# A change to a kernel

A Trainium2 kernel in raw Bass. Each change is traced through the code before it is run; then its result is given, and at the end why.

## The inputs

The reference program's inputs, by name, type and shape:

~~~text
x: float32 [1250, 512]
src: int32 [41250]
dst: int32 [41250]
L0_gnn_W1_l: float32 [512, 512]
L0_gnn_b1: float32 [512]
L0_gnn_W1_r: float32 [512, 512]
L0_gnn_W2_l: float32 [512, 512]
L0_gnn_b2: float32 [512]
L0_gnn_W2_r: float32 [512, 512]
L0_ffn_router_w1: float32 [128, 512]
L0_ffn_router_b1: float32 [128]
L0_ffn_router_w2: float32 [8, 128]
L0_ffn_router_b2: float32 [8]
L0_ffn_norm_s_w: float32 [512]
L0_ffn_norm_s_b: float32 [512]
L0_ffn_norm_t_w: float32 [512]
L0_ffn_norm_t_b: float32 [512]
L0_ffn_sp_in_w: float32 [4, 1536, 512]
L0_ffn_sp_in_b: float32 [4, 1536]
L0_ffn_sp_out_w: float32 [4, 512, 512]
L0_ffn_sp_out_b: float32 [4, 512]
L0_ffn_tq_w: float32 [4, 512, 512]
L0_ffn_tq_b: float32 [4, 512]
L0_ffn_tk_w: float32 [4, 512, 512]
L0_ffn_tk_b: float32 [4, 512]
L0_ffn_tv_w: float32 [4, 512, 512]
L0_ffn_tv_b: float32 [4, 512]
L0_ffn_tp_w: float32 [4, 512, 512]
L0_ffn_tp_b: float32 [4, 512]
L0_ffn_cross_in_w: float32 [1536, 512]
L0_ffn_cross_in_b: float32 [1536]
L0_ffn_cross_out_w: float32 [512, 512]
L0_ffn_cross_out_b: float32 [512]
L0_ffn_norm_mlp_w: float32 [512]
L0_ffn_norm_mlp_b: float32 [512]
L0_ffn_mlp_w1: float32 [2048, 512]
L0_ffn_mlp_b1: float32 [2048]
L0_ffn_mlp_w2: float32 [512, 2048]
L0_ffn_mlp_b2: float32 [512]
~~~

## The kernel

This version passes the check below. Parts that the changes do not touch are left out, as marked.

~~~python
from collections import namedtuple
from contextlib import ExitStack
import concourse.bass as bass
from concourse import mybir
F32 = mybir.dt.float32
F32R = mybir.dt.float32r
BF16 = mybir.dt.bfloat16
I32 = mybir.dt.int32
ALU = mybir.AluOpType
ACT = mybir.ActivationFunctionType
AX = mybir.AxisListType
ds = bass.ds
T, D, H, HD, NEXP = 1250, 512, 8, 64, 4
P = 125
NT = T // P
KC = D // 128
# ... lines 17 to 29 left out
CHUNKS = [(0, 512), (512, 512), (1024, 226)]
# ... lines 31 to 36 left out
ORDER = ["g1l", "g1r", "g2l", "g2r", "qs", "ks", "vs", "us", "qc", "qt", "kt", "vt", "ut", "kc", "vc", "uc"]
UNIT = {n: 4 * i for i, n in enumerate(ORDER)}
# ... lines 39 to 51 left out
class Chain:
    def __init__(self, eng, sem, base=0):
        self.eng, self.sem, self.base, self.n = eng, sem, base, 0
    def __call__(self, ins):
        self.n += 1
        ins.then_inc(self.sem, 1)
        self.eng.wait_ge(self.sem, self.base + self.n)
class Attn:
    def __init__(self, turn, causal):
        self.turn, self.causal = turn, causal
        self.S = NT // 2 if causal else NT
        self.N = H * self.S
        self.per = 2 * self.S
# ... lines 65 to 68 left out
        self.runs = [self.runs_of(k) for k in range(self.S)]
        self.cum = [sum(len(r) for r in self.runs[:k]) for k in range(self.S + 1)]
# ... lines 71 to 80 left out
    def parts(self, n):
        k = n % self.S
# ... lines 83 to 90 left out
    def runs_of(self, k):
        found = []
        for bank, (j0, count) in enumerate(self.spans):
            for part, (_, _, blocks, first) in enumerate(self.parts(k)):
                lo, hi = max(j0, first), min(j0 + count, first + blocks)
                if lo < hi:
                    found.append((bank, part, lo, hi))
# ... lines 98 to 102 left out
    def run(self, n, bank):
        upto = sum(1 for r in self.runs[n % self.S] if r[0] <= bank)
        return self.runs0 + n // self.S * self.cum[-1] + self.cum[n % self.S] + upto
    def group(self, m):
        return self.groups0 + m + 1
    def group_of(self, n):
        h, k = divmod(n, self.S)
        return 3 * h + k // 2 if self.causal else n // 2
    def pairs_of(self, m):
# ... lines 112 to 115 left out
        if second is not None:
            found.append((second, 252 * (2 * first + 2), 2 * second + 2))
        return found
    def chunks(self, m):
        found = []
        for at, (pair, offset, count) in enumerate(self.pairs_of(m)):
# ... lines 122 to 125 left out
    def gathered(self, n):
        if not self.causal:
            return (n - 3) // 2 if n >= 3 and n % 2 else None
        h, k = divmod(n, self.S)
# ... lines 130 to 132 left out
    def broadcast(self, n):
# ... lines 134 to 136 left out
        for j, (k, head, g) in enumerate(((18, 2, 2), (20, 3, 0), (23, 3, 2))):
# ... lines 138 to 149 left out
def gnn_ffn_program(nc, x, src, dst, weights, qkv_bias, out_bias, row_bias, ln_cols, mlp_b1,
                    router_w1, router_w2, router_b1, router_b2, out):
    with ExitStack() as ctx:
        def sb(name, shape, dt=F32):
            return ctx.enter_context(nc.sbuf_tensor(name, shape, dt))
        def sem(name):
            return ctx.enter_context(nc.semaphore(name))
        F = sb("F", [128, 22872])
        R = sb("R", [128, 22740], F32R)
        w_raw = sb("w_raw", [128, 2, 512])
        w_hi = sb("w_hi", [128, 4, 512], F32R)
        w_lo = sb("w_lo", [128, 4, 512], F32R)
# ... lines 162 to 183 left out
        def flat(a):
            return ps[:, 3 * a:3 * a + 3, :].rearrange("p a b -> p (a b)")
        def rows(a):
            return a.rearrange("p (i f) -> p i f", i=NT)
        def cols(a):
            return a.rearrange("p (k t) -> p k t", k=KC)
        AT = F[:, 0:NT * TA].rearrange("p (h d) -> p h d", h=NT)
        RW = rows(F[:, 12700:17820])
        ZT = cols(F[:, 17872:22872])
# ... lines 193 to 224 left out
        QK = F[:, 0:10000].rearrange("p (j m t) -> p j m t", j=2, m=KC)
        V = rows(F[:, 10000:15120])
        XR = cols(F[:, 10000:15000])
        PW = F[:, 15120:17872].rearrange("p (b t) -> p b t", b=2)
        PB = PW[:, :, 0:T]
        ACC = rows(F[:, 0:5120])
        XL = rows(F[:, 4880:10000])
        YL = V
# ... lines 233 to 239 left out
        X0 = (cols(R[:, 0:5000]), cols(R[:, 5000:10000]))
        X1 = (cols(R[:, 10000:15000]), cols(R[:, 15000:20000]))
# ... lines 242 to 250 left out
        K_CUTS = [slice(lo, min(lo + 314, T)) for lo in range(0, T, 314)]
# ... lines 252 to 254 left out
        def spread_views(K):
            whole = [t[0:P, 2:4, :].rearrange("p s (i d) -> p (s i) d", d=128) for t in (w_hi, w_lo)]
            if K.causal:
                rest = [t[0:P, 1, 0:256].rearrange("p (i d) -> p i d", d=128) for t in (w_hi, w_lo)]
# ... lines 259 to 264 left out
        def probs_run(K, n, p, part, lo, hi):
            m, (i, _, _, first) = K.group_of(n), K.parts(n)[part]
# ... lines 267 to 271 left out
        zt_d = nc.dram_tensor("zt_d", [128, KC, T], F32, kind="Internal").ap()
        xt_d = nc.dram_tensor("xt_d", [128, KC, T], F32, kind="Internal").ap()
        qc_d = nc.dram_tensor("qc_d", [128, KC, T], F32, kind="Internal").ap()
# ... lines 275 to 277 left out
        const_ok, small_in, w_split, w_used = (sem(n) for n in ("const_ok", "small_in", "w_split", "w_used"))
        w_in = [sem("w_in0"), sem("w_in1")]
        ln_names = "src0 src1 var std nrm tr ev lk"
        ln0, ln2, ln3 = (Sems(sem, n, ln_names) for n in ("lnx", "lnz", "lnm"))
        y_norm, y_ready = sem("y_norm"), sem("y_ready")
        x_in = [sem(f"x_in{i}") for i in range(3)]
        ln1 = Sems(sem, "h", "nrm tr ev lk")
        sp = {n: Sems(sem, "cut_" + n, names) for n, names in
              dict(x="hi lo", h="hi lo", s="val hi lo", os="hi lo", t="val hi lo st0 st1", ot="hi lo", oc="hi lo",
                   m="hi lo").items()}
        pj = {n: Sems(sem, "prod_" + n, names) for n, names in
              dict(g="ps a v", qk="a", v="ps v", u="a v t", uc="ps v", m1="a v t", m2="ps a v").items()}
        A = Sems(sem, "att", "qin0 qin1 cut scores negmax exp tr hi lo pv inv ihi ilo bc bot post norm lk")
        KS_, KT_, KC_ = Attn(0, False), Attn(1, True), Attn(2, False)
        KT_.after(KS_)
        KC_.after(KT_)
        ag = [Sems(sem, f"agg{n}", "hi lo pe cnt dv") for n in range(2)]
        e = Sems(sem, "edge", "in_ lk tr mm mmd mmi base flags ev")
        key_ready, lo_sq, lo_ready, oh_used, at_zero, at_added = (
            sem(n) for n in ("key_ready", "lo_sq", "lo_ready", "oh_used", "at_zero", "at_added"))
        far = Sems(sem, "far", "lk ready used added")
        at_done = sem("at_done")
        r = Sems(sem, "router", "in_ sums row tr col h he l i lk")
        bcol_in = [sem(f"bcol_in{i}") for i in range(4)]
        ocol_in = [sem(f"ocol_in{i}") for i in range(2)]
# ... lines 303 to 309 stand in the diff
            value = rinv.rearrange("p (b i) -> p i b", b=2)[:, i0:i1, :].unsqueeze(3).to_broadcast([P, i1 - i0, 2, HD])
            return hi, lo, value
        block = ctx.enter_context(nc.Block())
        @block.sync
        def _(eng):
            def load_units(unit, count, dram):
                for j in range(count):
                    if not isinstance(unit, int) or unit + j >= 2:
                        eng.wait_ge(w_split, 2 * (unit + j) - 2)
                    eng.dma_start(w_raw[:, j % 2, :], weights[ds(dram + j, 1), :, :].rearrange("a p c -> p (a c)")
                                  ).then_inc(w_in[j % 2], 16)
            def load_row(n, row):
# ... lines 322 to 330 left out
            def load_heads(K):
                for hp in range(H // 2):
                    for b in range(2):
                        if hp:
                            eng.wait_ge(A.scores, K.super((2 * hp + b - 1) * K.S - 1))
# ... lines 336 to 342 left out
            for n, (lo, hi) in enumerate(X_LOADS):
# ... lines 344 to 373 left out
            eng.dma_start(zt_d, ZT).then_inc(zt_st, 16)
            load_units(UNIT["ks"], 8, e_s * 16 + (S0 + 4))
            eng.wait_ge(pj["qk"].a, 8)
            eng.wait_ge(zt_st, 16)
            load_heads(KS_)
            load_units(UNIT["us"], 4, e_s * 16 + (S0 + 12))
            load_units(UNIT["qc"], 4, C0)
            eng.dma_start(bcol[:], qkv_bias[2 * NEXP, :, :]).then_inc(bcol_in[1], 16)
            load_row(3, e_t + ROWB["vt"])
            eng.wait_ge(sp["os"].lo, KC)
            eng.wait_ge(zt_st, 16)
            eng.dma_start(ZT, zt_d).then_inc(zt_in, 16)
            eng.wait_ge(pj["u"].v, 4)
# ... lines 387 to 400 stand in the diff
            load_units(UNIT["ut"], 4, e_t * 16 + (T0 + 12))
            eng.wait_ge(A.cut, 26 * H)
            eng.wait_ge(sp["t"].st0, 32)
            eng.wait_ge(sp["t"].st1, 32)
            eng.dma_start(XR, xt_d).then_inc(xr_in, 16)
            eng.dma_start(bcol[:], qkv_bias[2 * NEXP, :, :]).then_inc(bcol_in[3], 16)
            load_row(4, ROWB["vc"])
            eng.wait_ge(qc_st, 16 * 4)
            eng.dma_start(QK[:, 0, :, :], qc_d).then_inc(qc_in, 16)
            load_units(UNIT["kc"], 8, C0 + 4)
            eng.wait_ge(pj["qk"].a, 24)
# ... lines 412 to 415 left out
            eng.dma_start(XL[0:P], x1_d.rearrange("i p f -> p i f")).then_inc(ln3.src0, 16)
# ... lines 417 to 421 left out
            for i in range(NT):
                eng.wait_ge(fin, i + 1)
                eng.dma_start(out[i, :, :], ACC[0:P, i, :]).then_inc(out_st, 16)
            eng.wait_ge(out_st, 16 * NT)
        @block.gpsimd
        def _(eng):
# ... lines 428 to 443 left out
            def hi_part(to, a):
                return eng.tensor_tensor(to, a, zero[0:to.shape[0], :].to_broadcast(list(to.shape)), ALU.add)
            def cut_unit(u, s):
# ... lines 447 to 455 left out
                hi_part(w_hi[:, s, :], w_raw[:, s % 2, :]).then_inc(w_split, 1)
                eng.wait_ge(w_split, 2 * u + 1)
                eng.tensor_tensor(w_lo[:, s, :], w_raw[:, s % 2, :], w_hi[:, s, :].bitcast(F32), ALU.subtract
                                  ).then_inc(w_split, 1)
            def cut_units(unit, end):
                for u in range(unit, end):
                    cut_unit(u, u % 4)
            def spread(K, hp):
# ... lines 464 to 467 left out
                for part in range(2):
                    hi, lo, value = inverse_part(K, part)
                    eng.tensor_tensor(hi, value, zero[0:P, :].unsqueeze(2).unsqueeze(3).to_broadcast(list(hi.shape)),
                                      ALU.add).then_inc(A.ihi, 1)
                    eng.wait_ge(A.ihi, 2 * q + part + 1)
                    eng.tensor_tensor(lo, value, hi.bitcast(F32), ALU.subtract).then_inc(A.ilo, 1)
            def unit_r():
                eng.wait_ge(x1_st, 16 * NT)
                hi_part(ident_r[:, 0:P], ident[0:P, 0:P]).then_inc(unit_ok, 1)
                eng.tensor_tensor(ident_r[:, P:P + 1], zero[0:P, :], zero[0:P, :], ALU.add).then_inc(unit_ok, 1)
# ... lines 478 to 484 left out
            def residual_rows():
# ... lines 486 to 488 left out
                for i in range(NT):
                    y = YL[0:P, i, :]
                    eng.tensor_scalar(y, XL[0:P, i, :], mr1[0:P, i, 0:1], mr1[0:P, i, 1:2], ALU.subtract, ALU.mult
                                      ).then_inc(y_norm, 1)
                    eng.wait_ge(y_norm, i + 1)
                    eng.tensor_tensor(y, y, brow[0:P, :], ALU.add).then_inc(y_ready, 1)
# ... lines 495 to 498 left out
            def cut_heads(K):
                for hp in range(H // 2):
                    for b in range(2):
# ... lines 502 to 507 left out
                        for part, sl in enumerate(K_CUTS):
                            keys, top_ = KS[b][64:128, sl], KT[64:128, 0:sl.stop - sl.start]
                            eng.tensor_tensor(top_, keys.bitcast(F32), zero[64:128, :].to_broadcast(list(top_.shape)),
                                              ALU.add).then_inc(A.cut, 1)
                            eng.wait_ge(A.cut, n0 + 2 + 2 * part)
                            eng.tensor_tensor(keys, keys.bitcast(F32), top_.bitcast(F32), ALU.subtract
                                              ).then_inc(A.cut, 1)
                            eng.wait_ge(A.cut, n0 + 3 + 2 * part)
# ... lines 516 to 518 left out
                        eng.tensor_tensor(QSL[b], QSL[b].bitcast(F32), QSH[b].bitcast(F32), ALU.subtract
# ... lines 520 to 529 left out
                        eng.tensor_tensor(VS[b][:, :, 64:128], vh, VS[b][:, :, 0:64].bitcast(F32), ALU.subtract
                                          ).then_inc(A.cut, 1)
                    if hp:
                        if hp == 1:
                            eng.wait_ge(w_used, UNIT[("us", "ut", "uc")[K.turn]])
                        spread(K, hp - 1)
                u = UNIT[("us", "ut", "uc")[K.turn]]
# ... lines 537 to 544 left out
            cut_units(4, UNIT["us"])
            unit_r()
            cut_heads(KS_)
            cut_units(UNIT["us"] + ahead(KS_), UNIT["ut"])
# ... lines 549 to 552 left out
            for i in range(NT):
                tk = slice(P * i, P * i + P)
                eng.wait_ge(ln3.ev, i + 3)
                eng.tensor_tensor(X0[0][:, :, tk], ZT[:, :, tk], zero[:, :].unsqueeze(2).to_broadcast([128, KC, P]),
                                  ALU.add).then_inc(sp["m"].hi, 1)
# ... lines 558 to 561 left out
        def _(eng):
            def three(to, ah, al, bh, bl, first, last):
                eng.matmul(to, ah, bh, start=first, stop=False)
                eng.matmul(to, al, bh, start=False, stop=False)
                return eng.matmul(to, ah, bl, start=False, stop=last)
            def turn(L, b, i, source=None):
                eng.wait_ge(L.nrm, i + 1)
                eng.wait_ge(L.ev, i + 1)
                t = 2 if L is ln2 else b
                for k in range(KC):
                    a = TB[0:P, t, 128 * k:128 * k + 128] if source is None else source[:, 128 * k:128 * k + 128]
                    ins = eng.transpose(ps[:, 6 + b, P * k:P * k + P], a, ident[0:P, 0:P])
                ins.then_inc(L.tr, 1)
            def product_cols(J, unit, X, free, n0=0, k_ready=None, k0=0, last=None, rows=None):
                for m in range(4):
                    eng.wait_ge(w_split, 2 * (unit + m) + 2)
                    if not isinstance(n0, int) or n0 + m >= 2:
                        eng.wait_ge(free, n0 + m - 1)
                    if rows is not None and m < 2:
# ... lines 581 to 593 stand in the diff
                    eng.wait_ge(free, n0 + i - 1)
                tk = slice(P * i, P * i + P)
                if i == 0:
                    eng.wait_ge(w_split, 2 * (unit + k) + 2)
                    if ready is not None:
                        eng.wait_ge(ready, k0 + k + 1)
                ins = three(ps[0:P, 6 + i % 2, :], X[0][:, k, tk], X[1][:, k, tk],
                            w_hi[:, k, :], w_lo[:, k, :], k == 0, k == KC - 1)
                if i == NT - 1 and k < KC - 1:
                    ins.then_inc(w_used, 1)
                if k == KC - 1:
                    ins.then_inc(J.ps, 1)
                    if i == NT - 1:
                        eng.wait_ge(J.ps, n0 + NT)
                        eng.sem_inc(w_used, 1)
            def product_tile(J, i, unit, X, free, n0=0, ready=None, k0=0):
                for k in range(KC):
                    product_part(J, i, k, unit, X, free, n0, ready, k0)
            def product_rows(J, unit, X, free, n0=0, ready=None, k0=0, again=False, evicted=None):
                for lo, hi in BLOCKS:
                    for k in range(KC):
                        if lo == 0:
                            eng.wait_ge(w_split, 2 * (unit + k) + 2)
                            if ready is not None:
                                eng.wait_ge(ready, k0 + k + 1)
                        for i in range(lo, hi):
                            tk = slice(P * i, P * i + P)
# ... lines 621 to 624 left out
                            if k == 0 and i in (2, 5) and evicted is not None:
                                eng.wait_ge(evicted[0], evicted[1] - (1 if i == 2 else 0))
                            ins = three(ps[0:P, bank_of(i), :], X[0][:, k, tk], X[1][:, k, tk],
                                        w_hi[:, k, :], w_lo[:, k, :], k == 0, k == KC - 1)
                            if k == KC - 1:
                                ins.then_inc(J.ps, 1)
                        if hi == NT and k < KC - 1:
                            ins.then_inc(w_used, 1)
                eng.wait_ge(J.ps, n0 + NT)
# ... lines 634 to 695 left out
            def scores(K, n):
                h, k = divmod(n, K.S)
# ... lines 698 to 701 left out
                for i, first, blocks, _ in K.parts(n):
# ... lines 703 to 707 left out
                    while at < end:
# ... lines 709 to 715 left out
                        piece = flat(n % 2)[0:P, at:to]
# ... lines 717 to 719 left out
                        if diagonal:
                            d = max(at, d0)
                            col = d - d0 + 1 - odd
                            ins = eng.matmul(flat(n % 2)[0:P, d:to], ident_r[:, 0:P], mask_r[:, col:col + to - d],
# ... lines 724 to 726 left out
            def turn_probs(K, n):
                eng.wait_ge(A.exp, K.super(n))
                for bank, (j0, count) in enumerate(K.spans):
# ... lines 730 to 733 left out
            def values(K, m, lo, hi):
                h = m // K.G
                if lo == 0:
                    last = 2 * m + 1 if not K.causal else h * K.S + min(2 * (m % 3) + 1, K.S - 1)
# ... lines 738 to 740 left out
                    if K.held_by(m) is not None:
# ... lines 742 to 751 left out
            def spread_inverses(K, pair, j, bank):
                q = K.pairs0 + pair
                eng.wait_ge(A.ilo, 2 * q + (2 if j == 2 else 1))
                if K.turn == 0 and pair == 0 and j == 0:
                    eng.wait_ge(unit_ok, 2)
                for t, i in enumerate(range(4 * j, min(NT, 4 * j + 4))):
# ... lines 758 to 762 left out
            def attend(K):
                if K.causal:
                    eng.wait_ge(unit_ok, 1)
                    eng.wait_ge(mask_ok, 3)
                scores(K, 0)
                for n in range(K.N + 2):
                    h, k = divmod(n, K.S)
# ... lines 770 to 784 left out
                    if K.broadcast(n) is not None:
# ... lines 786 to 801 left out
            for g in range(NG):
                group(g)
                i, k = g // KC, g % KC
                if i < NT:
                    product_part(pj["g"], i, k, UNIT["g1l"], X0, pj["g"].v, ready=sp["x"].lo)
                elif i < 2 * NT:
                    product_part(pj["g"], i - NT, k, UNIT["g1r"], X0, pj["g"].v, n0=NT)
# ... lines 809 to 812 left out
            product_rows(pj["g"], UNIT["g2l"], X0, pj["g"].v, n0=2 * NT, ready=sp["h"].lo)
            product_rows(pj["g"], UNIT["g2r"], X0, pj["g"].v, n0=3 * NT, again=True)
# ... lines 815 to 820 left out
            for k in range(KC):
                ins = eng.matmul(ps[:, 5, k:k + 1], prow[:, 128 * k:128 * k + 128], ones[0:1, 0:1], start=True, stop=True)
            ins.then_inc(r.tr, 1)
            eng.wait_ge(r.in_, 32)
            eng.wait_ge(r.col, 1)
            for k in range(KC):
                ins = eng.matmul(ps[:, 5, 8:9], w1r[:, 128 * k:128 * k + 128], rt[:, 1 + k:2 + k],
                                 start=(k == 0), stop=(k == KC - 1))
            ins.then_inc(r.h, 1)
            eng.wait_ge(r.he, 1)
            eng.matmul(ps[0:1, 5, 16:24], rt[:, 5:6], w2r, start=True, stop=True).then_inc(r.l, 1)
            product_cols(pj["qk"], UNIT["qs"], X0, pj["qk"].a, n0=0, k_ready=sp["s"].lo)
            product_cols(pj["qk"], UNIT["ks"], X0, pj["qk"].a, n0=4)
# ... lines 834 to 841 stand in the diff
            product_rows(pj["v"], UNIT["vt"], X0, pj["v"].v, n0=1 * NT, evicted=(pj["qk"].a, 20))
            eng.wait_ge(pj["v"].v, 1 * NT + 8)
            attend(KT_)
            product_cols(pj["u"], UNIT["ut"], X1, pj["u"].v, n0=4, k_ready=sp["ot"].lo)
            product_cols(pj["qk"], UNIT["kc"], X0, pj["qk"].a, n0=20, k_ready=pj["u"].t, k0=4,
                         last=(pj["u"].v, 8))
            product_rows(pj["v"], UNIT["vc"], X0, pj["v"].v, n0=2 * NT, evicted=(pj["qk"].a, 24))
            eng.wait_ge(pj["v"].v, 2 * NT + 8)
            attend(KC_)
            for i in range(NT + 2):
                if i < NT:
                    product_tile(pj["uc"], i, UNIT["uc"], X1, pj["uc"].v, ready=sp["oc"].lo)
                if i >= 2:
# ... lines 855 to 857 left out
                    for k in range(KC):
# ... lines 859 to 861 left out
            def mlp(q):
                u = 8 * q + UNIT["mlp"]
                if isinstance(q, int):
                    eng.wait_ge(sp["m"].lo, NT)
                product_cols(pj["m1"], u, X0, pj["m1"].a, n0=4 * q,
                             rows=None if isinstance(q, int) else (pj["m2"].v, NT * q - 5, NT * q - 2))
                product_rows(pj["m2"], u + 4, X1, pj["m2"].v, n0=NT * q, ready=pj["m1"].t, k0=4 * q,
# ... lines 869 to 873 left out
        def _(eng):
# ... lines 875 to 878 left out
            def cols_out(L, b, i, func=ACT.Copy):
                eng.wait_ge(L.tr, i + 3)
                eng.activation(ZT[:, :, ds(i * P, P)],
                               ps[:, 6 + b, 0:KC * P].rearrange("p (k t) -> p k t", k=KC), func).then_inc(L.ev, 1)
            def cut_hi(S, get, X, affine):
                for k in range(KC):
                    if affine:
                        eng.wait_ge(S.val, k + 1)
                    eng.activation(X[0][:, k, :], get(k), ACT.Copy).then_inc(S.hi, 1)
            def bias_cols(J, unit, dst_, bias, scale, n0=0):
                for m in range(4):
                    eng.wait_ge(w_used, unit + m + 1)
                    eng.activation(dst_[:, m, :], flat(m % 2)[:, 0:T], ACT.Identity, bias=bias[:, m:m + 1],
                                   scale=scale).then_inc(J.a, 1)
            def attend(K):
                def exponentials(n):
# ... lines 895 to 897 left out
                    h = n // K.S
                    for part, (i, at, blocks, first) in enumerate(K.parts(n)):
                        u = NT * (h % 2) + i
                        ins = eng.activation(PW[0:P, n % 2, P * first:P * first + P * blocks],
                                             flat(n % 2)[0:P, at:at + P * blocks], ACT.Exp,
                                             bias=ngm[0:P, 2 * (n % 2) + part:2 * (n % 2) + part + 1],
                                             accum_out=rsum[:, h // 2 % 2, u:u + 1])
                    ins.then_inc(A.exp, 1)
                def probs_hi(n):
# ... lines 907 to 909 left out
                    for bank, part, lo, hi in K.runs[n % K.S]:
                        j0 = K.spans[bank][0]
                        eng.wait_ge(A.tr, K.bank(n, bank))
                        eng.activation(probs_run(K, n, 0, part, lo, hi),
                                       ps[0:P, 3 * (n % 2) + bank, P * (lo - j0):P * (hi - j0)]
                                       .rearrange("p (c t) -> p c t", c=hi - lo), ACT.Copy).then_inc(A.hi, 1)
                def bottom(m):
# ... lines 917 to 920 left out
                    eng.activation(comb[m % 2][:, 0:w], ps[64:128, pair_bank(m), 0:w], ACT.Copy).then_inc(A.bot, 1)
                exponentials(0)
                for n in range(K.N + 2):
# ... lines 924 to 927 left out
                    if K.gathered(n) is not None:
                        bottom(K.gathered(n))
                    if n == K.ends:
# ... lines 931 to 933 left out
                        for part in range(2):
                            hi, _, value = inverse_part(K, part)
                            eng.activation(hi, value, ACT.Copy).then_inc(A.ihi, 1)
            eng.wait_ge(e.tr, 1)
            for bank, t in ((4, loT), (5, keyT)):
                eng.activation(t[:, 0:EC].rearrange("p (q j) -> p j q", j=EJ),
                               ps[0:P, bank, 0:EC].rearrange("p (j q) -> p j q", j=EJ), ACT.Copy).then_inc(e.ev, 1)
# ... lines 941 to 946 left out
            cut_hi(sp["x"], lambda k: ZT[:, k, :], X0, False)
            def rows_hi(J, n0, first_i=0, end_i=NT, at=bank_of):
                for i in range(first_i, end_i):
                    eng.wait_ge(J.ps, n0 + i + 1)
                    eng.activation(Y[0][0:P, i, :], ps[0:P, at(i), :], ACT.Copy).then_inc(J.a, 1)
            def aggregate(layer):
                A, L = ag[layer], (ln1, ln2)[layer]
                def stage(i):
                    for h in range(2):
                        eng.wait_ge(A.pe, 2 * i + h + 1)
                        eng.activation(AS[0][h], AT[0:P, 5 * h:5 * h + 5, ds(i * P, P)], ACT.Copy).then_inc(A.hi, 1)
                def finish(i, b):
                    cols_out(L, b, i, ACT.Copy if layer else ACT.Relu)
# ... lines 960 to 991 left out
            eng.wait_ge(sp["x"].lo, KC)
            squares(0)
            for g in range(NG):
# ... lines 995 to 997 left out
                i = (g - KC - 1) // KC
                if g % KC == 1 and 0 <= i < NT:
# ... lines 1000 to 1004 left out
            cut_hi(sp["h"], lambda k: ZT[:, k, :], X0, False)
            rows_hi(pj["g"], 2 * NT)
            aggregate(1)
            eng.wait_ge(r.tr, 1)
            eng.wait_ge(x1_st, 16 * NT)
            eng.activation(prow, ps[0:1, 4, :], ACT.Copy, scale=1.0 / T).then_inc(r.row, 1)
            eng.wait_ge(r.tr, 2)
            eng.activation(rt[:, 1:5], ps[:, 5, 0:4], ACT.Copy).then_inc(r.col, 1)
            eng.wait_ge(small_in, 64)
            eng.wait_ge(r.h, 1)
            eng.activation(rt[:, 5:6], ps[:, 5, 8:9], ACT.Gelu, bias=rt[:, 0:1]).then_inc(r.he, 1)
            cut_hi(sp["s"], lambda k: PB[:, k % 2, :], X0, True)
            eng.wait_ge(biasq, 1)
# ... lines 1018 to 1035 stand in the diff
            bias_cols(pj["qk"], UNIT["kt"], QK[:, 1], bcol[:, 4:8], 1.0)
            attend(KT_)
            cut_out(sp["ot"], KT_)
            out_hi(pj["u"], 4)
            eng.wait_ge(bcol_in[3], 16)
            bias_cols(pj["qk"], UNIT["kc"], QK[:, 1], bcol[:, 4:8], 1.0)
            attend(KC_)
            cut_out(sp["oc"], KC_)
            for i in range(NT + 2):
                if i < NT:
                    eng.wait_ge(ln3.var, i + 1)
                    eng.activation(sd[0:P, i % 2, 0:1], mv[0:P, i % 2, 1:2], ACT.Sqrt, bias=eps_t[0:P, :]
                                   ).then_inc(ln3.std, 1)
                if i >= 2:
                    j = i - 2
                    eng.wait_ge(ln3.tr, j + 3)
                    for k in range(KC):
                        ins = eng.activation(ZT[:, k, P * j:P * j + P], ps[:, 4 + j % 2, P * k:P * k + P],
                                             ACT.Identity, bias=lncol[:, 5, k:k + 1], scale=lncol[:, 4, k:k + 1])
                    ins.then_inc(ln3.ev, 1)
            def mlp(q):
                for m in range(4):
# ... lines 1058 to 1061 left out
                    eng.activation(PB[:, m % 2, :], flat(m % 2)[:, 0:T], ACT.Gelu, bias=b1).then_inc(pj["m1"].a, 1)
# ... lines 1063 to 1066 left out
        def _(eng):
# ... lines 1068 to 1077 left out
            for j in range(2, NT):
                link(eng.scalar_tensor_tensor(out=h_f, in0=s_f, scalar=float(P * j), in1=h_f, op0=ALU.is_ge, op1=ALU.add))
            link(eng.scalar_tensor_tensor(out=l_f, in0=h_f, scalar=float(P), in1=s_f, op0=ALU.mult, op1=ALU.subtract))
            eng.scalar_tensor_tensor(out=k_f, in0=d_f, scalar=float(NT), in1=h_f, op0=ALU.mult, op1=ALU.add
                                     ).then_inc(e.mm, 1)
            d3 = d_f.rearrange("q (j p) -> q j p", j=EJ)
            link(eng.tensor_reduce(out=mm2[:, 0:3], in_=d3, op=ALU.min, axis=AX.X))
            eng.tensor_reduce(out=mm2[:, 3:6], in_=d3, op=ALU.max, axis=AX.X).then_inc(e.mm, 1)
# ... lines 1086 to 1091 left out
            for i in range(NT + 1):
                if i < NT:
                    for n, (lo, hi) in enumerate(X_LOADS):
# ... lines 1095 to 1097 left out
                if i:
# ... lines 1099 to 1101 left out
                    eng.tensor_scalar(XA[0:P, i - 1, :], XA[0:P, i - 1, :], mv[0:P, b, 0:1], sd[0:P, b, 1:2],
                                      ALU.subtract, ALU.mult).then_inc(ln0.nrm, 1)
# ... lines 1104 to 1107 left out
            link(eng.tensor_reduce(out=lowest, in_=four[:, 0, :, :], op=ALU.min, axis=AX.X))
            link(eng.tensor_reduce(out=highest, in_=four[:, 1, :, :], op=ALU.max, axis=AX.X))
            link(eng.tensor_scalar(ten, lowest, float(NT), None, ALU.mult))
            key4 = keyT.rearrange("p (g c) -> p g c", c=EG)
            link(eng.tensor_tensor(key4, key4, ten.unsqueeze(2).to_broadcast([P, NG, EG]), ALU.subtract))
# ... lines 1113 to 1117 left out
            link(eng.tensor_tensor(spans, highest[0:1, :], lowest[0:1, :], ALU.subtract))
            link(eng.tensor_reduce(out=top[:, 1:2], in_=spans, op=ALU.max, axis=AX.X))
            link(eng.tensor_tensor(above, highest[0:1, 0:NG - 8], lowest[0:1, 8:NG], ALU.is_ge))
            link(eng.tensor_reduce(out=top[:, 0:1], in_=above, op=ALU.max, axis=AX.X))
            eng.tensor_scalar(flags[:, 0:1], top[:, 0:1], 1.0, None, ALU.mult).then_inc(e.flags, 1)
            eng.tensor_scalar(flags[:, 1:2], top[:, 1:2], 1.0, None, ALU.mult).then_inc(e.flags, 1)
            def cut_lo(S, get, X):
                for k in range(KC):
                    eng.wait_ge(S.hi, k + 1)
                    eng.tensor_tensor(X[1][:, k, :], get(k), X[0][:, k, :].bitcast(F32), ALU.subtract).then_inc(S.lo, 1)
            def cut_affine(S, w, b, X, stored=False):
                for k in range(KC):
                    if k >= 2 and stored:
                        eng.wait_ge((S.st0, S.st1)[k % 2], 16)
                    if k >= 2:
                        eng.wait_ge(S.lo, k - 1)
                    eng.tensor_scalar(PB[:, k % 2, :], ZT[:, k, :], lncol[:, w, k:k + 1], lncol[:, b, k:k + 1],
                                      ALU.mult, ALU.add).then_inc(S.val, 1)
                    if k:
                        lo_affine(S, X, k - 1)
                lo_affine(S, X, KC - 1)
            def lo_affine(S, X, k):
                eng.wait_ge(S.hi, k + 1)
                eng.tensor_tensor(X[1][:, k, :], PB[:, k % 2, :], X[0][:, k, :].bitcast(F32), ALU.subtract
                                  ).then_inc(S.lo, 1)
            eng.wait_ge(ln0.ev, NT + 2)
            cut_lo(sp["x"], lambda k: ZT[:, k, :], X0)
            def rows_lo(J, a0, first_i=0, end_i=NT, at=bank_of):
                for i in range(first_i, end_i):
                    eng.wait_ge(J.a, a0 + i + 1)
                    eng.tensor_tensor(Y[1][0:P, i, :], ps[0:P, at(i), :], Y[0][0:P, i, :].bitcast(F32), ALU.subtract
                                      ).then_inc(J.v, 1)
            def row_bias(J, dst_, n0, i, at=bank_of):
                eng.wait_ge(J.ps, n0 + i + 1)
                eng.tensor_tensor(dst_[0:P, i, :], ps[0:P, at(i), :], brow[0:P, :], ALU.add).then_inc(J.v, 1)
            def rows_bias(J, dst_, n0, row):
                eng.wait_ge(row_in, 16 * row)
                for i in range(NT):
                    row_bias(J, dst_, n0, i)
                eng.wait_ge(J.v, n0 + NT)
                eng.sem_inc(row_free, 1)
            def aggregate(layer, nlo):
                A, L = ag[layer], (ln1, ln2)[layer]
                def stage_lo(i):
                    with eng.If(nlo > 0):
                        for h in range(2):
                            eng.wait_ge(A.hi, 2 * i + h + 1)
                            eng.tensor_tensor(AS[1][h], AT[0:P, 5 * h:5 * h + 5, ds(i * P, P)], AS[0][h].bitcast(F32),
                                              ALU.subtract).then_inc(A.lo, 1)
                def finish(i, b):
# ... lines 1168 to 1171 left out
                    if layer == 0:
# ... lines 1173 to 1175 left out
                        eng.scalar_tensor_tensor(out=TB[0:P, b, :], in0=ps[0:P, b, :], scalar=rc, in1=rw,
                                                 op0=ALU.mult, op1=ALU.add).then_inc(L.nrm, 1)
# ... lines 1178 to 1180 left out
                    c(eng.scalar_tensor_tensor(out=rw, in0=ps[0:P, b, :], scalar=rc, in1=rw, op0=ALU.mult, op1=ALU.add))
                    eng.sem_inc(A.dv, 1)
                    eng.wait_ge((L.src0, L.src1)[b], (i - b) * 8 + 16)
                    c(eng.tensor_tensor(rw, rw, TB[0:P, b, :], ALU.add))
# ... lines 1185 to 1190 left out
                    eng.tensor_scalar(TB[0:P, b, :], rw, mv[0:P, b, 0:1], sd[0:P, b, 1:2],
                                      ALU.subtract, ALU.mult).then_inc(ysum, 1)
# ... lines 1193 to 1198 left out
                    eng.tensor_scalar(TB[0:P, 2, :], TB[0:P, b, :], mv[0:P, b, 0:1], sd[0:P, b, 1:2],
                                      ALU.subtract, ALU.mult).then_inc(L.nrm, 1)
# ... lines 1201 to 1220 left out
            def add_group(g):
# ... lines 1222 to 1226 left out
                eng.tensor_tensor(to, ps[0:P, g % 4, 0:WK].rearrange("p (d h) -> p h d", h=NT), to, ALU.add
                                  ).then_inc(at_added, 1)
            def far_groups(extra):
# ... lines 1230 to 1232 left out
                with eng.If(extra > 0):
                    with eng.Fori(0, extra):
                        n = eng.snap(links)
                        eng.tensor_scalar(keyT, keyT, float(WK), None, ALU.subtract).then_inc(far.lk, 1)
                        eng.wait_ge(far.lk, n + 1)
                        eng.tensor_scalar(lowest, lowest, float(WD), float(T), ALU.add, ALU.min).then_inc(far.lk, 1)
# ... lines 1239 to 1242 left out
                        with eng.Fori(0, NG) as g:
                            now = eng.snap(done)
                            d0 = eng.value_load(first_d[0:1, ds(g, 1)], min_val=0, max_val=T)
                            for c in range(EG):
                                eng.tensor_scalar(oh_lo[:, 0, c, :], iota_b[:, 0:128], loT[:, ds(g * EG + c, 1)], 0.0,
                                                  ALU.add, ALU.is_equal)
# ... lines 1249 to 1253 left out
                            eng.tensor_tensor(to, ps[0:P, 0, 0:WK].rearrange("p (d h) -> p h d", h=NT), to, ALU.add
# ... lines 1255 to 1259 left out
            eng.wait_ge(sp["x"].lo, KC)
            eng.wait_ge(at_zero, 2)
            for g in range(NG + LAG):
# ... lines 1263 to 1266 left out
                i = (g - KC - 1) // KC
                if g % KC == 2 and 0 <= i < NT:
                    rows_lo(pj["g"], 0, i, i + 1, pair_bank)
                elif g % KC == 2 and NT <= i < 2 * NT:
# ... lines 1271 to 1281 left out
            cut_lo(sp["h"], lambda k: ZT[:, k, :], X0)
# ... lines 1283 to 1287 left out
            link(eng.tensor_tensor(rt[0:1, 24:32], ps[0:1, 5, 16:24], rt[0:1, 8:16], ALU.add))
            for j in range(2):
                lg = rt[0:1, 24 + 4 * j:28 + 4 * j]
                link(eng.tensor_reduce(out=rt[0:1, 32:33], in_=lg, op=ALU.max, axis=AX.X))
                link(eng.scalar_tensor_tensor(out=rt[0:1, 36:40], in0=lg, scalar=rt[0:1, 32:33], in1=rt[0:1, 16:20],
                                              op0=ALU.is_equal, op1=ALU.mult))
                link(eng.tensor_reduce(out=rt[0:1, 33:34], in_=rt[0:1, 36:40], op=ALU.max, axis=AX.X))
                eng.tensor_scalar(idx_i[0:1, j:j + 1], rt[0:1, 33:34], -1.0, 4.0, ALU.mult, ALU.add).then_inc(r.i, 1)
# ... lines 1296 to 1298 left out
            def attend(K):
                def greatest(n):
                    eng.wait_ge(A.scores, K.super(n))
                    for part, (_, at, blocks, _) in enumerate(K.parts(n)):
                        ins = eng.tensor_reduce(out=ngm[0:P, 2 * (n % 2) + part:2 * (n % 2) + part + 1],
                                                in_=flat(n % 2)[0:P, at:at + P * blocks], op=ALU.max, axis=AX.X,
                                                negate=True)
                    ins.then_inc(A.negmax, 1)
                def probs_lo(n):
                    for bank, part, lo, hi in K.runs[n % K.S]:
                        j0 = K.spans[bank][0]
                        eng.wait_ge(A.hi, K.run(n, bank))
                        eng.tensor_tensor(probs_run(K, n, 1, part, lo, hi),
                                          ps[0:P, 3 * (n % 2) + bank, P * (lo - j0):P * (hi - j0)]
                                          .rearrange("p (c t) -> p c t", c=hi - lo),
                                          probs_run(K, n, 0, part, lo, hi).bitcast(F32), ALU.subtract).then_inc(A.lo, 1)
                def output(m):
# ... lines 1316 to 1320 left out
                    for at, (pair, _, _) in enumerate(K.pairs_of(m)):
                        o = (ZT[64 * b:64 * b + 64, h // 2, 2 * P * pair:2 * P * pair + 2 * P]
# ... lines 1323 to 1326 left out
                        ins = eng.tensor_tensor(o, halves[0], halves[1], ALU.add)
# ... lines 1328 to 1334 left out
                def inverses_lo(pair):
                    for part in range(2):
                        eng.wait_ge(A.ihi, 2 * (K.pairs0 + pair) + part + 1)
                        hi, lo, value = inverse_part(K, part)
                        eng.tensor_tensor(lo, value, hi.bitcast(F32), ALU.subtract).then_inc(A.ilo, 1)
                def normalise(pair, j, bank):
# ... lines 1341 to 1344 left out
                    o = ZT[:, pair, P * i0:P * i1].rearrange("p (i t) -> p i t", t=P)
# ... lines 1346 to 1348 left out
                for n in range(K.N + 3):
                    if n + 1 < K.N:
                        greatest(n + 1)
                    if n < K.N:
                        probs_lo(n)
                    if n and K.gathered(n - 1) is not None:
                        output(K.gathered(n - 1))
                    if n == K.N or K.per < n < K.N and n % K.per == 1:
                        inverses(n // K.per - 1)
                    if K.broadcast(n) is not None:
                        pair, j, m = K.broadcast(n)
                        normalise(pair, j, pair_bank(m))
                    if n == K.ends:
# ... lines 1362 to 1368 stand in the diff
                        ins = eng.scalar_tensor_tensor(out=PB[:, m % 2, :], in0=flat(m % 2)[:, 0:T],
                                                       scalar=ocol[:, m:m + 1], in1=XR[:, m, :], op0=ALU.add, op1=ALU.add)
                    else:
# ... lines 1372 to 1378 stand in the diff
            cut_affine(sp["s"], 0, 1, X0)
            scaled_bias(1, bcol_in[0])
# ... lines 1381 to 1389 stand in the diff
            cut_affine(sp["t"], 2, 3, X0, stored=True)
            scaled_bias(3, bcol_in[2])
            rows_bias(pj["v"], V, 1 * NT, 4)
            attend(KT_)
            cut_lo(sp["ot"], lambda k: ZT[:, k, :], X1)
            eng.wait_ge(ocol_in[1], 16)
            eng.wait_ge(xr_in, 16)
            out_val(pj["u"], UNIT["ut"], 4, residual=True)
            rows_bias(pj["v"], V, 2 * NT, 5)
            attend(KC_)
            cut_lo(sp["oc"], lambda k: ZT[:, k, :], X1)
            J = pj["uc"]
            c = Chain(eng, ln3.lk)
            def attended(i):
                y = YL[0:P, i, :]
                eng.wait_ge(y_ready, i + 1)
# ... lines 1406 to 1412 stand in the diff
                eng.wait_ge(ln3.std, i + 1)
                c(eng.reciprocal(sd[0:P, b, 1:2], sd[0:P, b, 0:1]))
                eng.wait_ge(ln3.tr, i + 1)
                eng.tensor_scalar(TB[0:P, b, :], YL[0:P, i, :], mv[0:P, b, 0:1], sd[0:P, b, 1:2],
                                  ALU.subtract, ALU.mult).then_inc(ln3.nrm, 1)
            def lo_tile(i):
                tk = slice(P * i, P * i + P)
                eng.wait_ge(sp["m"].hi, i + 1)
                eng.tensor_tensor(X0[1][:, :, tk], ZT[:, :, tk], X0[0][:, :, tk].bitcast(F32), ALU.subtract
                                  ).then_inc(sp["m"].lo, 1)
            for i in range(NT + 3):
                if i < NT:
                    attended(i)
                if 1 <= i <= NT:
# ... lines 1427 to 1432 stand in the diff
            eng.wait_ge(pj["m2"].a, NT)
            def mlp(q):
                J1, J2 = pj["m1"], pj["m2"]
                for m in range(4):
                    eng.wait_ge(J1.a, 4 * q + m + 1)
                    if m == 0 and not isinstance(q, int):
                        eng.wait_ge(J2.ps, NT * q)
                    eng.tensor_scalar(X1[0][:, m, :], PB[:, m % 2, :], 1.0, None, ALU.mult).then_inc(J1.v, 1)
                    eng.wait_ge(J1.v, 4 * q + m + 1)
                    eng.tensor_tensor(X1[1][:, m, :], PB[:, m % 2, :], X1[0][:, m, :].bitcast(F32), ALU.subtract
                                      ).then_inc(J1.t, 1)
                for i in range(NT):
                    eng.wait_ge(J2.ps, NT * q + i + 1)
                    ins = eng.tensor_tensor(ACC[0:P, i, :], ps[0:P, bank_of(i), :], ACC[0:P, i, :], ALU.add)
# ... lines 1447 to 1453 left out
            for m in range(4):
                eng.wait_ge(J1.a, 4 * q + m + 1)
                eng.tensor_scalar(X1[0][:, m, :], PB[:, m % 2, :], 1.0, None, ALU.mult).then_inc(J1.v, 1)
                eng.wait_ge(J1.v, 4 * q + m + 1)
                eng.tensor_tensor(X1[1][:, m, :], PB[:, m % 2, :], X1[0][:, m, :].bitcast(F32), ALU.subtract
                                  ).then_inc(J1.t, 1)
            eng.wait_ge(J2.v, NT * q)
            for i in range(NT):
                eng.wait_ge(J2.ps, NT * q + i + 1)
                eng.tensor_tensor(ACC[0:P, i, :], ps[0:P, bank_of(i), :], ACC[0:P, i, :], ALU.add).then_inc(fin, 1)
                eng.wait_ge(fin, i + 1)
                eng.sem_inc(J2.v, 1)
def kernel(**inputs):
# ... lines 1467 to 1473 left out
    def by_blocks(w):
        return w.reshape(-1, 128, KC, 128).transpose(0, 3, 2, 1).reshape(-1, 128, 512)
# ... lines 1476 to 1492 left out
    data = {
# ... lines 1494 to 1503 left out
        "router_w1": f["router_w1"].T.reshape(KC, 128, 128).transpose(1, 0, 2).reshape(128, D),
# ... lines 1505 to 1518 left out
~~~

## The check

Each version is built for the chip and then run in the instruction-level simulator with its race detector on. The run must end, and the outputs must be finite and agree with the reference within bounds. A version can fail by a data race, a semaphore race, a deadlock, NaN or inf, wrong values, a read of memory that it has not written, or a refusal by the build. The simulator fills memory that was never written with NaN and refuses most reads of bytes that still belong to an earlier tile.

## Change 1, to the kernel above

~~~diff
--- before.py
+++ after.py
@@ -303,7 +303,7 @@
         row_in, row_free, xr_in, qc_st, qc_in, zt_in, x1_st, fin, out_st, biasq, mask_ok, ysum, zt_st, held = (
             sem(n) for n in ("row_in", "row_free", "xr_in", "qc_st", "qc_in", "zt_in", "x1_st", "fin", "out_st",
                              "biasq", "mask_ok", "ysum", "zt_st", "held"))
-        unit_ok = sem("unit_ok")
+        unit_ok, acc_ok = sem("unit_ok"), sem("acc_ok")
         def inverse_part(K, part):
             i0, i1, views = spread_views(K)[part]
             hi, lo = (v.rearrange("p i (b d) -> p i b d", b=2) for v in views)
@@ -387,14 +387,14 @@
             eng.dma_start(ocol[:], out_bias[ds(e_t + NEXP, 1), :, :].rearrange("a p c -> p (a c)")
                           ).then_inc(ocol_in[1], 16)
             load_units(UNIT["qt"], 4, e_t * 16 + T0)
+            for k in range(KC):
+                eng.wait_ge(sp["t"].val, k + 1)
+                eng.dma_start(xt_d[:, k, :], PB[:, k % 2, :]).then_inc((sp["t"].st0, sp["t"].st1)[k % 2], 16)
             for m in range(4):
                 eng.wait_ge(pj["qk"].a, 9 + m)
                 eng.dma_start(qc_d[:, m, :], QK[:, 0, m, :]).then_inc(qc_st, 16)
             eng.dma_start(bcol[:], qkv_bias[ds(e_t + NEXP, 1), :, :].rearrange("a p c -> p (a c)")
                           ).then_inc(bcol_in[2], 16)
-            for k in range(KC):
-                eng.wait_ge(sp["t"].val, k + 1)
-                eng.dma_start(xt_d[:, k, :], PB[:, k % 2, :]).then_inc((sp["t"].st0, sp["t"].st1)[k % 2], 16)
             load_units(UNIT["kt"], 8, e_t * 16 + (T0 + 4))
             eng.wait_ge(pj["qk"].a, 20)
             load_heads(KT_)
@@ -581,13 +581,19 @@
                         eng.wait_ge(rows[0], rows[1 + m])
                     if last is not None and m < 2:
                         eng.wait_ge(last[0], last[1] - 1 + m)
-                    for c, (lo, n) in enumerate(CHUNKS):
+                    def part(k, lo, n):
+                        wk = slice(128 * k, 128 * k + 128)
+                        return three(flat(m % 2)[:, lo:lo + n], w_hi[:, m, wk], w_lo[:, m, wk],
+                                     X[0][:, k, lo:lo + n], X[1][:, k, lo:lo + n], k == 0, k == KC - 1)
+                    if m == 0 and k_ready is not None:
                         for k in range(KC):
-                            if m == 0 and c == 0 and k_ready is not None:
-                                eng.wait_ge(k_ready, k0 + k + 1)
-                            wk = slice(128 * k, 128 * k + 128)
-                            ins = three(flat(m % 2)[:, lo:lo + n], w_hi[:, m, wk], w_lo[:, m, wk],
-                                        X[0][:, k, lo:lo + n], X[1][:, k, lo:lo + n], k == 0, k == KC - 1)
+                            eng.wait_ge(k_ready, k0 + k + 1)
+                            for lo, n in CHUNKS:
+                                ins = part(k, lo, n)
+                    else:
+                        for lo, n in CHUNKS:
+                            for k in range(KC):
+                                ins = part(k, lo, n)
                     ins.then_inc(w_used, 1)
             def product_part(J, i, k, unit, X, free, n0=0, ready=None, k0=0):
                 if k == 0 and (not isinstance(n0, int) or n0 + i >= 2):
@@ -834,8 +840,8 @@
             product_rows(pj["v"], UNIT["vs"], X0, pj["v"].v, n0=0 * NT, evicted=(pj["qk"].a, 8))
             eng.wait_ge(pj["v"].v, 0 * NT + 8)
             attend(KS_)
-            product_cols(pj["u"], UNIT["us"], X1, pj["u"].v, k_ready=sp["os"].lo)
-            product_cols(pj["qk"], UNIT["qc"], X0, pj["qk"].a, n0=8, k_ready=pj["u"].t,
+            product_cols(pj["u"], UNIT["us"], X0, pj["u"].v, k_ready=sp["os"].lo)
+            product_cols(pj["qk"], UNIT["qc"], X1, pj["qk"].a, n0=8, k_ready=pj["u"].t,
                          last=(pj["u"].v, 4))
             product_cols(pj["qk"], UNIT["qt"], X0, pj["qk"].a, n0=12, k_ready=sp["t"].lo)
             product_cols(pj["qk"], UNIT["kt"], X0, pj["qk"].a, n0=16)
@@ -1018,18 +1024,18 @@
             bias_cols(pj["qk"], UNIT["qs"], QK[:, 0], bcol_q, SCALE)
             bias_cols(pj["qk"], UNIT["ks"], QK[:, 1], bcol[:, 4:8], 1.0)
             attend(KS_)
-            def cut_out(S, K):
+            def cut_out(S, K, X=X1):
                 eng.wait_ge(A.norm, 3 * (K.pairs0 + H // 2))
-                cut_hi(S, lambda k: ZT[:, k, :], X1, False)
-            def out_hi(J, n0):
+                cut_hi(S, lambda k: ZT[:, k, :], X, False)
+            def out_hi(J, n0, X=X0):
                 for m in range(4):
                     eng.wait_ge(J.v, n0 + m + 1)
-                    eng.activation(X0[0][:, m, :], PB[:, m % 2, :], ACT.Copy).then_inc(J.a, 1)
-            cut_out(sp["os"], KS_)
-            out_hi(pj["u"], 0)
+                    eng.activation(X[0][:, m, :], PB[:, m % 2, :], ACT.Copy).then_inc(J.a, 1)
+            cut_out(sp["os"], KS_, X0)
+            out_hi(pj["u"], 0, X1)
+            cut_hi(sp["t"], lambda k: PB[:, k % 2, :], X0, True)
             eng.wait_ge(biasq, 2)
             bias_cols(pj["qk"], UNIT["qc"], QK[:, 0], bcol_q, SCALE)
-            cut_hi(sp["t"], lambda k: PB[:, k % 2, :], X0, True)
             eng.wait_ge(biasq, 3)
             eng.wait_ge(qc_st, 16 * 4)
             bias_cols(pj["qk"], UNIT["qt"], QK[:, 0], bcol_q, SCALE)
@@ -1362,7 +1368,7 @@
                         inverses_lo(H // 2 - 1)
                 for j in range(3):
                     normalise(H // 2 - 1, j, 7 - j % 2)
-            def out_val(J, unit, n0, residual=False):
+            def out_val(J, unit, n0, residual=False, X=X0):
                 for m in range(4):
                     eng.wait_ge(w_used, unit + m + 1)
                     if residual:
@@ -1372,7 +1378,7 @@
                         ins = eng.tensor_scalar(PB[:, m % 2, :], flat(m % 2)[:, 0:T], ocol[:, m:m + 1], None, ALU.add)
                     ins.then_inc(J.v, 1)
                     eng.wait_ge(J.a, n0 + m + 1)
-                    eng.tensor_tensor(X0[1][:, m, :], PB[:, m % 2, :], X0[0][:, m, :].bitcast(F32), ALU.subtract
+                    eng.tensor_tensor(X[1][:, m, :], PB[:, m % 2, :], X[0][:, m, :].bitcast(F32), ALU.subtract
                                       ).then_inc(J.t, 1)
             eng.wait_ge(small_in, 64)
             eng.wait_ge(r.h, 1)
@@ -1381,9 +1387,9 @@
             rows_bias(pj["v"], V, 0 * NT, 3)
             link = Chain(eng, A.lk)
             attend(KS_)
-            cut_lo(sp["os"], lambda k: ZT[:, k, :], X1)
+            cut_lo(sp["os"], lambda k: ZT[:, k, :], X0)
             eng.wait_ge(ocol_in[0], 16)
-            out_val(pj["u"], UNIT["us"], 0)
+            out_val(pj["u"], UNIT["us"], 0, X=X1)
             scaled_bias(2, bcol_in[1])
             eng.wait_ge(zt_in, 16)
             eng.wait_ge(pj["u"].t, 4)
@@ -1406,7 +1412,6 @@
                 eng.wait_ge(J.ps, i + 1)
                 eng.tensor_tensor(y, ps[0:P, 6 + i % 2, :], y, ALU.add).then_inc(J.v, 1)
                 eng.wait_ge(J.v, i + 1)
-                c(eng.tensor_tensor(ACC[0:P, i, :], y, XL[0:P, i, :], ALU.add))
                 stat(ln3, i % 2, y, c)
             def normed(i):
                 b = i % 2
@@ -1427,6 +1432,9 @@
                     normed(i - 1)
                 if i >= 3:
                     lo_tile(i - 3)
+            for i in range(NT):
+                eng.tensor_tensor(ACC[0:P, i, :], YL[0:P, i, :], XL[0:P, i, :], ALU.add).then_inc(acc_ok, 1)
+            eng.wait_ge(acc_ok, NT)
             eng.wait_ge(row_in, 16 * 7)
             for i in range(NT):
                 eng.tensor_tensor(ACC[0:P, i, :], ACC[0:P, i, :], brow[0:P, :], ALU.add).then_inc(pj["m2"].a, 1)
~~~

### Trace

1. Inventory, in diff order.
- New semaphore `acc_ok`.
- Sync: the four `xt_d` stores (PB, `sp["t"].val/st0/st1`) move ahead of the `qc_d` stores and the `bcol_in[2]` load.
- `product_cols`: for m = 0 with `k_ready`, k becomes the outer loop and CHUNKS the inner one (flat(0), banks 0 to 2).
- PE: us reads X0, qc reads X1.
- ScalarE: `cut_out` and `out_hi` take X. os is cut to X0 and u to X1. `cut_hi(sp["t"])` moves ahead of `bias_cols` of qc.
- VectorE: `out_val` takes X. os low parts go to X0, u low parts to X1.
- VectorE: the ACC additions leave `attended` for a later loop on `acc_ok`.

2. `acc_ok`: the printed lists give roughly 160 semaphores against the 256 on the core, of which some are reserved. One more has room as far as the printed lines show.

3. Does the reordered matmul loop break accumulation? CHUNKS are (0,512), (512,512) and (1024,226), which are 2048, 2048 and 904 bytes, one bank each. At k = 0 each chunk starts with `start=True`, which by the Trainium skill's PSUM page clears bits in that bank only. Trips k = 1, 2, 3 then add to banks 0, 1, 2 in turn, and `stop` falls at k = 3 of each. The three open groups are in three banks, so none clears another. `ins` ends as the (k = 3, chunk 2) matmul, and matmuls complete in order, so the `w_used` increment still covers all of them. `part` is called at once, so its captured m is current.

4. Banks 1 and 2 used to be touched only after all four `k_ready` waits, and now after the first. Each caller needs its own check.
- qs: `sp["s"].lo` ≥ 1 comes from VectorE after the whole second aggregation in its stream, and it needs ScalarE's `S.hi`. The router uses banks 4 and 5.
- us: `sp["os"].lo` ≥ 1 follows ScalarE's `eng.wait_ge(A.norm, ...)`, hence every attention read of the banks.
- qc: `last=(pj["u"].v, 4)` makes m = 0 wait u.v ≥ 3 before the loop. u tile 2 was the last user of flat(0), and its eviction is a single instruction over all T columns.
- qt: n0 = 12 gives `wait_ge(free, 11)`, the eviction of qc m = 2.
- ut: `ot.lo` behaves like `os.lo`.
- kc: `last` gives u.v ≥ 7 and free gives qk.a ≥ 19.

All six have the three banks empty before k = 0.

5. X0/X1 swap, writers against older readers. `cut_out(sp["os"], KS_, X0)` and `cut_lo(sp["os"], ..., X0)` write R[0:10000] after all normalisations. The last normalise depends on the last broadcast matmul, which is after all scores and value matmuls in PE order. GpSimd's head cuts fed those scores and values. So nothing of KS_ still reads that half. The exact aliases in R are left out, but both halves were already overwritten at this stage.

`out_hi(..., X1)` and `out_val(..., X=X1)` write R[10000:20000] after u.v ≥ 1, later still. Pairing: us reads X0 on `os.lo`, whose producers are `cut_hi(..., X)` with X = X0 and `cut_lo(sp["os"], ..., X0)`. qc reads X1 on `u.t`, whose producers are `out_hi(pj["u"], 0, X1)` and `out_val(..., X=X1)`. The names agree.

6. Can `cut_hi(sp["t"])` overwrite X0 while us still reads it? It waits `sp["t"].val` ≥ 1. VectorE reaches that only after `eng.wait_ge(pj["u"].t, 4)`. u.t = 4 comes after `wait_ge(w_used, unit + m + 1)` at m = 3, w_used ≥ 32, the completion of the last us matmul. The low part follows `S.hi`. qc may still run, but on X1, which t does not write. The purpose of the swap is therefore met.

The next writer of X1 is `load_heads(KT_)`, issued after qk.a ≥ 20; head cuts of KT_ take their q and k from it. That is beyond qc. The cuts' own waits are left out. `cut_out(sp["ot"])` comes much later.

7. Does the new ScalarE order deadlock? ScalarE now needs val = 1..4 before evicting qc.
- VectorE gives val 1 and 2 after `scaled_bias(2)`, `zt_in` and u.t.
- val 3 needs st0 ≥ 16 and lo ≥ 1, and val 4 needs st1 ≥ 16 and lo ≥ 2.
- The stores are now directly after `load_units(UNIT["qt"], 4, ...)`.
- That load waits at unit 39 for w_split ≥ 76, the cut of unit 37.

Slot 1 last held unit 33, qc m = 1, so the slot needs w_used ≥ 34 (the wait itself is among the left-out lines). qc m = 0 and m = 1 wait free 7 and 8 (ks evictions), u.v 3 and 4, and u.t 1..4. None needs a qc eviction. PE stops only at m = 2, on qk.a ≥ 9, with w_used already 34.

So the load finishes, store 0 and store 1 run, val 3 and 4 follow, `cut_hi` ends, `biasq` 2 is present, and qk.a 9 releases qc m = 2. Had the stores stayed behind `wait_ge(pj["qk"].a, 9 + m)`, a cycle would exist; the sync hunk removes it.

8. `bcol_in[2]` still follows qk.a ≥ 12 in sync, so bcol and bcol_q are no longer read by the qc bias when replaced. `scaled_bias(3)` waits for it after `cut_affine`, and nothing before that point in sync needs `scaled_bias(3)`. The qt eviction waits `biasq` 3 and `qc_st` 64 as before.

PB: u's users end at u.t 4. Slot k%2 is rewritten at k = 2 after st0 ≥ 16 and lo ≥ 1, and lo ≥ 1 implies hi ≥ 1. The completion of stores 2 and 3 against KT_'s first exponentials lies on left-out lines. The move issues those stores earlier and changes no wait printed there.

9. ACC loop. ACC row i is F[512i : 512i+512], XL row j starts at 4880+512j, YL at 10000. ACC row 9 is 4608:5120 and covers the first 240 words of XL row 0. Is XL row 0 read before? Trip 0 reads it and trip 9 writes over it, on one in-order engine with eight instructions between, so the write cannot precede the read. GpSimd's reads of XL precede `y_ready` 10, already waited by `attended(9)`.

10. Is YL intact in the late loop? After `J.v` ≥ i+1, YL row i is only read, by `stat` and `normed`; `normed` writes TB. PB at 15120 onward and ZT at 17872 are outside 10000:15120. `c` counts its own increments, so one fewer per row shifts nothing. `stat` still follows the `J.v` wait. The second pass over ACC follows `eng.wait_ge(acc_ok, NT)` = 10, fed by ten single increments of one engine. Output stores wait on `fin`, later. Of what `attended` signals, PE's uc tiles wait only on `J.v`. The MLP accumulates into ACC later in the same VectorE stream.

11. Operand legality: ACC, YL and XL are fp32 SBUF slices all starting at partition 0. X0 and X1 are both F32R with equal shapes, so the swapped operands keep dtype and size.

12. Weighing: no step reached a fault. The riskiest new access is ScalarE writing X0 for t while qc is in flight, closed by `eng.wait_ge(pj["u"].t, 4)` together with qc reading X1. Next is the ScalarE/sync cycle, closed by the stores' new place before the qk.a waits. Residual doubt lies in left-out waits of `cut_unit`, `cut_heads` and `scaled_bias`. The forecast is a pass.

Verdict before the run: it passes the check (chance of passing: 84 in 100).

### Result

The version failed with a data race.

~~~text
RaceCondition: Single-core race (core 0)
WRITE(F) without proper synchronization with prior op READ(F) which is DVE instruction #1710, but this WRITE is only synchronized with DVE instructions through #1706.
Prior Instruction I-21652 : DVE TensorTensor out=[dt.float32@F_set:[[22872, 125], [1, 512]]] in=[dt.float32@F_set+10000:[[22872, 125], [1, 512]], dt.float32@F_set+4880:[[22872, 125], [1, 512]]] op=AluOpType.add  update:S[acc_ok]++1
Current Instruction I-21661 : DVE TensorTensor out=[dt.float32@F_set+4608:[[22872, 125], [1, 512]]] in=[dt.float32@F_set+14608:[[22872, 125], [1, 512]], dt.float32@F_set+9488:[[22872, 125], [1, 512]]] op=AluOpType.add  update:S[acc_ok]++1
~~~

## Trying a fix

DVE instruction #1710 (I-21652) is trip 0 of the new ACC loop: it reads F+10000, YL row 0, and F+4880, XL row 0, words 4880:5392. I-21661, nine instructions on, is trip 9: it writes F+4608, ACC row 9, words 4608:5120. Words 4880:5120 are shared, and DVE is only synchronized through #1706. Step 9 saw the overlap but took queue order for completion. In `attended`, `c(...)` waited after each addition; the moved line only does `.then_inc(acc_ok, 1)`, and `eng.wait_ge(acc_ok, NT)` stands after the whole loop. A repair must order trip 0's completion before trip 9's write. Only ACC row 9 reaches XL, so one wait before the last trip suffices, and the additions stay out of `attended`. The later `brow` loop reads no XL.

~~~diff
--- before.py
+++ after.py
@@ -1434,4 +1434,6 @@
                     lo_tile(i - 3)
             for i in range(NT):
+                if i == NT - 1:
+                    eng.wait_ge(acc_ok, i)
                 eng.tensor_tensor(ACC[0:P, i, :], YL[0:P, i, :], XL[0:P, i, :], ALU.add).then_inc(acc_ok, 1)
             eng.wait_ge(acc_ok, NT)
~~~

At i = 9 the wait asks for 9, exactly the increments of trips 0 to 8, which are already issued, so it cannot deadlock. It covers #1710, and the tenth increment is ordered after it, so no semaphore race arises. The final wait for NT = 10 stays right. Other ACC rows end at 4608, below XL. The remaining risk is a second fault hidden behind this one, in the X0/X1 swap or the moved stores, whose left-out waits cannot be checked. Chance of passing: 88 in 100.

The patched version passed the check.

The run confirms that a wait before trip 9 removes the reported race; it was not made on a chip. The patch cures the fault but adds more order than needed: trip 9 waits for trips 0 to 8, though only trip 0 reads the bytes it writes. No part of the change is undone, and the printed code shows no second place to mend.

## Why change 1 failed

The deciding rule comes from the message: a write over bytes that an earlier VectorE instruction reads needs an ordering by a wait or an explicit drain, even on the same engine. Before the change, the `c(...)` around the addition supplied it.

A chip would probably not be harmed. The Trainium skill's PSUM page calls the VectorE queue strict FIFO, and its VectorE page says one intervening op removed the stale read it measured; here eight intervene.

The trace in hindsight. Step 9 went wrong. It found the exact pair, then closed it with "on one in-order engine with eight instructions between, so the write cannot precede the read". That assumed the race detector accepts queue order.

The printed code showed otherwise. `Chain.__call__` exists to make an engine wait on its own increment, and `eng.wait_ge(J1.v, 4 * q + m + 1)` in VectorE's `mlp` does the same between a write and the read after it. `cut_affine` even does it for a write after a read: `eng.wait_ge(S.lo, k - 1)` waits for VectorE's own `lo_affine` to have read a `PB` slot before VectorE rewrites it. The removed line was a `c(...)` call, so a wait left with it. Step 10 said of `c` that "one fewer per row shifts nothing", which is right for the count but leaves out the ordering lost. It used `eng.wait_ge(acc_ok, NT)` for the second pass over `ACC`; standing after the loop, that wait cannot order trip 9 after trip 0.

The reasoning for the X0/X1 swap, the matmul loops and the moved stores agrees with the patched version's pass.

To carry over. When an instruction leaves a self-waiting chain for a loop that waits only at its end, compute the overlap of each trip's write with earlier trips' reads in aliased views. Under this race detector, such an overlap between two VectorE instructions needs a wait or an explicit drain between the two, whatever their queue order.
